# A change to a kernel

A Trainium2 kernel in raw Bass. Each change is traced through the code before it is run; then its result is given, and at the end why.

## The inputs

From the reference program:

~~~python
kernel_name = 'mk_perceiver_d1_seqx_r4_3489e7'
~~~

The reference program's inputs, by name, type and shape:

~~~text
x: float32 [32, 32, 512]
ctx_512: float32 [32, 257, 128]
L0_xattn_Wq: float32 [2048, 512]
L0_xattn_w_kc_q: float32 [16, 128, 384]
L0_xattn_w_kc_kv: float32 [16, 128, 128]
L0_xattn_W_qr: float32 [16, 384, 64]
L0_xattn_W_kr: float32 [16, 128, 64]
L0_xattn_Wo: float32 [512, 2048]
L0_attn_ln_w: float32 [512]
L0_attn_ln_b: float32 [512]
L0_attn_W_in: float32 [512, 2576]
L0_attn_dt_bias: float32 [16]
L0_attn_A_log: float32 [16]
L0_attn_D: float32 [16]
L0_attn_norm_w: float32 [1024]
L0_attn_W_out: float32 [1024, 512]
L0_attn_fc1_w: float32 [512, 2048]
L0_attn_fc1_b: float32 [2048]
L0_attn_fc2_w: float32 [2048, 512]
L0_attn_fc2_b: float32 [512]
L0_ffn_gate_weight: float32 [8, 512]
L0_ffn_gate_w: float32 [8, 352, 512]
L0_ffn_up_w: float32 [8, 352, 512]
L0_ffn_down_w: float32 [8, 512, 352]
L0_ffn_sh_gate_w: float32 [704, 512]
L0_ffn_sh_up_w: float32 [704, 512]
L0_ffn_sh_down_w: float32 [512, 704]
~~~

## The kernel

This version passes the check below. Parts that the changes do not touch are left out, as marked.

~~~python
from contextlib import ExitStack
import concourse.bass as bass
from concourse import mybir
F32 = mybir.dt.float32
F32R = mybir.dt.float32r
U32 = mybir.dt.uint32
ALU = mybir.AluOpType
ACT = mybir.ActivationFunctionType
AX_X = mybir.AxisListType.X
P = 128
B, S, D = 32, 32, 512
L = 257
TOK = B * S
TT = TOK // P
DC = D // P
# ... lines 16 to 20 left out
HS = H * S
# ... lines 22 to 30 left out
class Names:
    def __init__(self, nc, ctx, tag, side=None):
        self.nc, self.ctx, self.tag, self.side = nc, ctx, tag, side
    def sb(self, name, shape, dt=F32):
        return self.ctx.enter_context(self.nc.sbuf_tensor(f"{self.tag}_{name}", shape, dt, side=self.side))
    def sem(self, name):
        made = self.nc.alloc_semaphore(f"{self.tag}_{name}")
        SEMAPHORES.append(made)
        return made
class Parts:
    pass
# ... lines 42 to 47 left out
class Norm:
# ... lines 49 to 83 left out
    def low_part(self, v, t):
        toks = slice(t * P, (t + 1) * P)
        v.wait_ge(self.hi_done, t + 1)
        v.tensor_tensor(self.g["xT_lo"][:, :, toks], self.bank(t), self.g["xT_hi"][:, :, toks].bitcast(F32),
# ... lines 88 to 93 left out
    def late_rows(self, act, t):
        act.wait_ge(self.shifted, 1)
        act.activation(self.xn[:, t, :], self.g["x"][:, ORDER[t], :], ACT.Identity, bias=self.shift[:, t, :],
# ... lines 97 to 109 left out
    def high_part(self, act, t):
        act.wait_ge(self.transposed, t + 1)
        act.activation(self.g["xT_hi"][:, :, t * P:(t + 1) * P], self.bank(t), ACT.Copy).then_inc(self.hi_done, 1)
class AffineNorm:
    def __init__(self, n, g, first, once, twice, scaled):
        self.g, self.first, self.once, self.twice, self.scaled = g, first, once, twice, scaled
# ... lines 116 to 132 left out
    def rows(self, v, i, r):
# ... lines 134 to 137 left out
        out, done = ((self.once, self.first_done), (self.twice, self.normed))[r]
        v.tensor_scalar(out, self.g["x"][:, t, :], self.mv[:, t, 0:1], self.rstd[:, t, r:r + 1],
                        ALU.subtract, ALU.mult).then_inc(done, 1)
    def add(self, pool, i):
# ... lines 142 to 144 left out
        pool.tensor_tensor(self.g["x"][:, t, :], self.g["x"][:, t, :], self.once, ALU.add).then_inc(self.x_added, 1)
    def transpose(self, pe, i, bank):
        pe.wait_ge(self.normed, i + 1)
        for c in range(DC):
            m = pe.transpose(self.g["psum"][:, bank, c * P:(c + 1) * P], self.twice[:, c * P:(c + 1) * P], self.g["ident"][:])
        m.then_inc(self.transposed, 1)
    def scale(self, act, i, bank):
# ... lines 152 to 154 left out
        for c in range(DC):
            act.activation(self.scaled[:, c, :], self.g["psum"][:, bank, c * P:(c + 1) * P], ACT.Identity, scale=wb[:, 0, c:c + 1],
                           bias=wb[:, 1, c:c + 1]).then_inc(self.scaled_ok, 1)
    def high_part(self, act, i):
        act.wait_ge(self.scaled_ok, DC * (i + 1))
        act.activation(self.columns("xT_hi", i), self.scaled, ACT.Copy).then_inc(self.hi_done, 1)
    def low_part(self, e, i):
        e.wait_ge(self.hi_done, i + 1)
        e.tensor_tensor(self.columns("xT_lo", i), self.scaled, self.columns("xT_hi", i).bitcast(F32), ALU.subtract).then_inc(self.lo_done, 1)
class TileNorm(Norm):
# ... lines 165 to 187 left out
    def high_part(self, act, t):
        act.wait_ge(self.transposed, t + 1)
        act.activation(self.columns("xT_hi", t), self.bank(t), ACT.Copy).then_inc(self.hi_done, 1)
    def low_part(self, v, t):
        v.wait_ge(self.hi_done, t + 1)
        v.tensor_tensor(self.columns("xT_lo", t), self.bank(t), self.columns("xT_hi", t).bitcast(F32),
# ... lines 194 to 200 left out
def attention_operands(g):
    halves = [g["xT_hi"][:, c, :] for c in range(DC)] + [g["xT_lo"][:, c, :] for c in range(2)]
# ... lines 203 to 205 left out
def heads_programs(nc, d, g, q, G_hi, G_lo, rows, cols):
    psum, x, xT_hi, xT_lo, ident = g["psum"], g["x"], g["xT_hi"], g["xT_lo"], g["ident"]
# ... lines 208 to 210 left out
    with ExitStack() as ctx:
        n = Names(nc, ctx, "heads")
# ... lines 213 to 251 left out
        def gpsimd(pool):
            norm.prepare(pool)
            norm.root(pool, 0)
            pool.wait_ge(tables, 32)
            pool.wait_ge(g["tail_stored"], 16)
            for b in range(B):
                if b == 1:
                    norm.root(pool, 1)
                src, kvr = raws[b % RAW], kvx[:, b % KVB, 0, :, :]
                pool.wait_ge(raw_in[b % RAW], 16 * (b // RAW + 1))
                wait(pool, kv_out[b % KVB], 16 * (b // KVB))
                if b < KVB:
                    norm.wait_rows(pool, ORDER.index(TT - KVB + b))
                wait(pool, rot_sum, b)
                pool.tensor_tensor(kvr, src, cosb[:], ALU.mult).then_inc(rot_mid, 1)
                pool.tensor_tensor(turn[:, :, 0:64], src[:, :, 64:128], sinb[:, :, 0:64], ALU.mult).then_inc(rot_mid, 1)
                pool.tensor_tensor(turn[:, :, 64:128], src[:, :, 0:64], sinb[:, :, 64:128], ALU.mult).then_inc(rot_read, 1)
                pool.wait_ge(rot_mid, 2 * (b + 1))
                pool.wait_ge(rot_read, b + 1)
                pool.tensor_tensor(kvr, kvr, turn[:], ALU.add).then_inc(rot_sum, 1)
                pool.wait_ge(rot_sum, b + 1)
                if b % 2 == 0:
                    pool.wait_ge(tail_in[b // 2 % 2], 16 * (b // 4 + 1))
                pool.tensor_tensor(kvr, kvr, tailb[:, b // 2 % 2, b % 2:b % 2 + 1, :].to_broadcast([P, 2, P]),
                                   ALU.subtract).then_inc(rot, 1)
        def sync(sp):
# ... lines 278 to 291 left out
            def load_context(b):
                wait(sp, rot_read, b - RAW + 1)
                sp.dma_start(raws[b % RAW], d["ctx"][(b + KEPT) % B, 0:2 * P, :].rearrange("(c p) k -> p c k", p=P)).then_inc(raw_in[b % RAW], 16)
# ... lines 295 to 304 left out
            sp.dma_start(row, d["ctx"][:, L - 1, :]).then_inc(loaded, 16)
# ... lines 306 to 339 left out
        def tensor(pe):
# ... lines 341 to 360 left out
            def features(p, half):
# ... lines 362 to 366 left out
                for c in range(DC):
                    m = passes(pe, psum[:, RB + half, :], A_hi[:, c, :], A_lo[:, c, :], xT_hi[:, c, cols], xT_lo[:, c, cols],
# ... lines 369 to 391 left out
            def idle_turns(count):
                for _ in range(count):
# ... lines 394 to 575 left out
    made = Parts()
    made.gpsimd, made.sync, made.tensor, made.scalar, made.vector = gpsimd, sync, tensor, scalar, vector
    made.rot, made.kvT_ok, made.g_kept, made.kept, made.first_lo, made.first_q = rot, kvT_ok, g_kept, kept, first_lo, first_q
    return made
def attention_programs(nc, d, g, q, G_hi, G_lo, rows, cols, xT2_hi, xT2_lo, up, heads):
    psum, x, ident, tailT = g["psum"], g["x"], g["ident"], g["tailT"]
# ... lines 582 to 585 left out
    with ExitStack() as ctx:
        n = Names(nc, ctx, "att")
# ... lines 588 to 590 left out
        once, twice = (q[:, place_of(b), :] for b in (18, 19))
        scaled = q[:, place_of(9)::2, HS - P:HS]
        norm = AffineNorm(n, {**g, "xT_hi": xT2_hi, "xT_lo": xT2_lo}, 0, once, twice, scaled)
# ... lines 594 to 596 left out
        cT_lo = [n.sb("cT_lo", [P, H, P], F32R)[:], g["xT_lo"][:, 2:4, :].rearrange("p c (h k) -> p (c h) k", k=P)]
# ... lines 598 to 624 left out
        def sync(sp):
            kv_out = g["kv_out"]
            KVB = len(kv_out)
            sp.wait_ge(heads.rot, B)
            def load_columns(s):
                b = turn_of(s)
                sp.wait_ge(kv_out[b % KVB], 16 * (b // KVB + 1))
                if s > KEPT:
                    sp.wait_ge(kvT_ok, s - DONE)
                sp.dma_start(cols[:], d["kv_all"][b, :, LM:2 * LM]).then_inc(cols_in, 16)
            def load_rows(s):
                if s > KEPT:
                    sp.wait_ge(kv_ok, s)
                sp.dma_start(rows[:], d["kv_all"][turn_of(s), :, 0:LM]).then_inc(rows_in, 16)
            sp.dma_start(g["wb"][:], d["ln_wb"]).then_inc(wb_in, 16)
            load_columns(KEPT)
            load_rows(KEPT)
            load_columns(KEPT + 1)
            load_columns(KEPT + 2)
            for u in range(KVB):
                sp.wait_ge(kv_out[u], 16 * (B - KEPT) // KVB)
            sp.wait_ge(kv_ok, KEPT)
            sp.wait_ge(kvT_ok, KEPT - DONE)
            for t in range(2, TT):
                sp.dma_start(x[:, t, :], d["x"][t * P:(t + 1) * P, :]).then_inc(g["x_back"], 16)
            for s in range(KEPT + 1, B):
                load_rows(s)
                if s + 2 < B:
                    load_columns(s + 2)
            sp.wait_ge(q_ok, B - DONE)
            sp.dma_start(up.raw1[:], d["fc1"][0]).then_inc(up_in, 16)
# ... lines 656 to 757 left out
        def scalar(act):
# ... lines 759 to 769 left out
            def exponentials(b, i):
# ... lines 771 to 773 left out
                for j in (2 * i, 2 * i + 1):
                    act.activation(pr(b)[:, j, :], scores_of(b, i)[:, j % 2, :], ACT.Exp, bias=low[:, p, j:j + 1],
# ... lines 776 to 782 left out
            def context_hi(b):
# ... lines 784 to 786 left out
                act.activation(cT_hi[:, t % 2, :, u * S:(u + 1) * S], psum[:, CT, :].rearrange("p (h s) -> p h s", s=S),
                               ACT.Identity, bias=tailT[:, b:b + 1]).then_inc(c_hi_ok, 1)
# ... lines 789 to 811 left out
            act.activation(up.w1_hi[:, 0, :, :], up.raw1[:], ACT.Copy).then_inc(up_hi_ok, 1)
        def vector(v):
# ... lines 814 to 846 left out
            for s in range(B + 2 + BPT):
# ... lines 848 to 865 left out
                if s == B + 2 + BPT - 1:
                    v.wait_ge(up_hi_ok, 1)
                    v.tensor_tensor(up.w1_lo[:, 0, :, :], up.raw1[:], up.w1_hi[:, 0, :, :].bitcast(F32), ALU.subtract).then_inc(up_ok, 1)
# ... lines 869 to 873 left out
    made = Parts()
    made.gpsimd, made.sync, made.tensor, made.scalar, made.vector = gpsimd, sync, tensor, scalar, vector
    return made
def phase_opening(nc, heads, attention):
    with nc.Block() as block:
        @block.gpsimd
        def _(pool):
            heads.gpsimd(pool)
            attention.gpsimd(pool)
        @block.sync
        def _(sp):
            heads.sync(sp)
            attention.sync(sp)
        @block.tensor
        def _(pe):
            heads.tensor(pe)
            attention.tensor(pe)
        @block.scalar
        def _(act):
            heads.scalar(act)
            attention.scalar(act)
        @block.vector
        def _(v):
            heads.vector(v)
            attention.vector(v)
DI, HD, NST, NH, NX = 1024, 64, 64, 16, 4
REP = NH // NX
ZC = DI // P
FEATS = 2 * ZC + 2
# ... lines 903 to 906 left out
AHEAD = 2
def cum_rows(sp, cumd, to, cum_in, t):
    sp.dma_start(to.rearrange("p h t -> p (h t)"),
                 cumd[t, :, :, :].rearrange("b (o h) t -> b o (h t)", o=1).to_broadcast([BPT, S, NH * S])).then_inc(cum_in, 16)
def mask_sums(pool, sums, mask):
    return pool.tensor_tensor(sums, sums, mask[:].rearrange("p (o t) -> p o t", o=1).to_broadcast([P, NH, S]), ALU.add)
def argument(v, W, bias, t):
    return v.tensor_tensor(W[:, t, :, :], W[:, t, :, :],
                           bias[:, t, :].rearrange("p (h o) -> p h o", o=1).to_broadcast([P, NH, S]), ALU.add)
def scores(pe, g, front, t):
    feat, bank = front.feat, {0: 4, 1: 6}.get(t, 0)
    for m in range(2):
        for b in range(BPT):
            cols = slice(t * P + b * S, t * P + (b + 1) * S)
            for r in range(2):
                rows = slice(64 * r, 64 * (r + 1))
                i = pe.matmul(g["psum"][b * S:(b + 1) * S, bank + r, m * P:(m + 1) * P], feat[rows, B0 + m, cols],
                              feat[rows, C0 + REP * m:C0 + REP * (m + 1), cols], start=True, stop=True)
    i.then_inc(front.s_ready, 1)
def weigh(v, g, front, t):
    bank = {0: 4, 1: 6}.get(t, 0)
    v.wait_ge(front.s_ready, t + 1)
    w = front.W[:, t, :, :].rearrange("p (m r j) t -> p m r (j t)", m=2, r=2)
    v.tensor_tensor(w, g["psum"][:, bank:bank + 2, 0:HALF // 2].rearrange("p r (m q) -> p m r q", m=2), w,
# ... lines 931 to 937 stand in the diff
            k = 2 * m + r
            for b in range(BPT):
                rows = slice(b * S, (b + 1) * S)
                i = pe.matmul(g["psum"][64 * r:64 * (r + 1), y_bank(t) + b, m * P:(m + 1) * P],
                              front.xt[rows, t, k * HD:(k + 1) * HD], front.W[rows, t, REP * k:REP * (k + 1), :], start=True, stop=True)
    i.then_inc(front.y_ready, 1)
def gate(v, g, front, t):
    v.wait_ge(front.y_ready, t + 1)
    toks, bank = slice(t * P, (t + 1) * P), y_bank(t)
    v.tensor_tensor(front.y[:].rearrange("p c (b t) -> p b c t", b=BPT),
                    g["psum"][:, bank:bank + BPT, 0:ZC * S].rearrange("p b (c t) -> p b c t", t=S),
                    front.feat[:, Z0:Z0 + ZC, toks].rearrange("p c (b t) -> p b c t", b=BPT), ALU.mult).then_inc(front.y_ok, 1)
# ... lines 950 to 955 left out
def project_programs(nc, n, d, g, mlp, feat, xt, bias, cumd, front):
    psum, xT_hi, xT_lo, ident = g["psum"], g["xT_hi"], g["xT_lo"], g["ident"]
    XB, CM, TR = 4, 6, 4
    n = Names(nc, n.ctx, "proj")
    raw, w_hi, w_lo = mlp.raw1[:], mlp.w1_hi[:, 0, :, :], mlp.w1_lo[:, 0, :, :]
    slot = [slice(0, P), slice(P, 2 * P)]
    spare = feat[:, FEATS - 6:FEATS, :].rearrange("p f k -> p (f k)")
# ... lines 963 to 966 left out
    b2, wo_raw = mlp.raw2[:, 0, :], mlp.raw2[:, 1, :]
# ... lines 968 to 970 left out
    mag, u, w1, wm = (mlp.s1[:, 0, i * TT * NH:(i + 1) * TT * NH].rearrange("p (t h) -> p t h", h=NH) for i in range(4))
    cumT = mlp.s1[0:NH, :, :]
    loaded, w_hi_ok, w_ok, f_ready, f_kept = [n.sem("loaded0"), n.sem("loaded1")], n.sem("w_hi_ok"), n.sem("w_ok"), n.sem("f_ready"), n.sem("f_kept")
# ... lines 974 to 992 left out
    def sync(sp):
        def load(k, p):
            wait(sp, w_ok, k - 1)
            sp.dma_start(raw[:, :, slot[p]], d["w_feat"][k]).then_inc(loaded[p], 16)
        sp.wait_ge(mlp.w_ok, mlp.all_split)
        load(0, 0)
        load(1, 1)
        sp.dma_start(b2, d["fc2_b"]).then_inc(b2_in, 16)
        for k in range(2, FEATS):
            load(k, k % 2)
            if k == 6:
                sp.dma_start(wo_raw, d["w_out"][0]).then_inc(wo_in, 16)
            if k - 8 in range(1, ZC):
                sp.wait_ge(wo_ok, k - 8)
                sp.dma_start(wo_raw, d["w_out"][k - 8]).then_inc(wo_in, 16)
            if k == 7:
                sp.wait_ge(cumT_ok, 1)
                sp.dma_start(cumd.rearrange("a b h t -> h (a b) t"),
                             cumT.rearrange("h c (a t) -> h (c a) t", t=S)).then_inc(cum_stored, 16)
            if k == 9:
                sp.wait_ge(cum_stored, 16)
            if k - 9 in range(TT // 2):
                for t in (2 * (k - 9), 2 * (k - 9) + 1):
                    if t == TT - 1:
                        sp.wait_ge(zeroed, 16 * NT)
                    cum_rows(sp, cumd, W[:, t, :, :], cum_in[t], t)
    def gpsimd_first(pool):
        pool.memset(zeros, 0.0).then_inc(zero_set, 1)
    def gpsimd(pool):
        pool.wait_ge(b2_in, 16)
        pool.wait_ge(mlp.dn_ok, mlp.all_down)
        for t in range(TT):
            pool.tensor_tensor(g["x"][:, t, :], g["x"][:, t, :], b2, ALU.add).then_inc(x_plus, 1)
        pool.wait_ge(tables, 48)
        for t in range(TT):
            pool.wait_ge(cum_in[t], 16)
            mask_sums(pool, W[:, t, :, :], mask).then_inc(masked, 1)
        for t in range(AHEAD):
            add_skip(pool, front, t)
    def tensor(pe):
        def chunk(k, p):
            pe.wait_ge(w_ok, k + 1)
            for half in range(NHALF):
                bank = 2 * p + half
                if k == FEATS - 1 and half == 1:
                    pe.wait_ge(front.w_full, 1)
                    pe.wait_ge(front.w_ok, AHEAD)
                    outputs(pe, g, front, 0)
                wait(pe, f_kept, 2 * (k - 2) + half + 1)
                cols = slice(half * HALF, (half + 1) * HALF)
                for c in range(DC):
                    m = passes(pe, psum[:, bank, :], w_hi[:, c, slot[p]], w_lo[:, c, slot[p]],
                               xT_hi[:, c, cols], xT_lo[:, c, cols], c == 0, c == DC - 1)
                m.then_inc(f_ready, 1)
        def x_and_dt(t):
# ... lines 1048 to 1050 left out
            for c in range(DC):
                m = passes(pe, psum[:, XB + t % 2, 0:XD], xT_hi[:, c, toks], xT_lo[:, c, toks],
                           wx_hi[:, c, :], wx_lo[:, c, :], c == 0, c == DC - 1)
            m.then_inc(xd_ready, 1)
        pe.wait_ge(mlp.act_ok, mlp.all_up)
        for k in range(FEATS):
            chunk(k, k % 2)
            if k == 0:
                pe.wait_ge(mlp.dn_ok, mlp.all_down)
# ... lines 1060 to 1071 left out
            if k == 15:
# ... lines 1073 to 1075 left out
                for t in range(AHEAD):
                    scores(pe, g, front, t)
    def split_hi(act, k, p):
        act.wait_ge(loaded[p], 16 * (k // 2 + 1))
        wait(act, f_ready, 2 * (k - 1))
        act.activation(w_hi[:, :, slot[p]], raw[:, :, slot[p]], ACT.Copy).then_inc(w_hi_ok, 1)
    def scalar_first(act):
        act.wait_ge(mlp.dn_ready, mlp.all_down - TT)
# ... lines 1084 to 1087 left out
    def scalar(act):
        def keep(k, p):
            for half in range(NHALF):
                if k == FEATS - 1 and half == 1:
                    act.wait_ge(cum_stored, 16)
                    gated_hi(act, front, 0)
                act.wait_ge(f_ready, 2 * k + half + 1)
                act.activation(feat[:, k, half * HALF:(half + 1) * HALF], psum[:, 2 * p + half, :],
                               ACT.Silu if k >= Z0 else ACT.Copy).then_inc(f_kept, 1)
        for k in range(FEATS):
            keep(k, k % 2)
            if k + 2 < FEATS:
# ... lines 1100 to 1112 left out
            if k - 5 in range(ZC):
                c = k - 5
                if c == 0:
                    act.wait_ge(tables, 48)
                    act.wait_ge(mlp.dn_ready, mlp.all_down)
# ... lines 1118 to 1132 left out
    def vector(v):
# ... lines 1134 to 1138 left out
        def keep_dt(t):
# ... lines 1140 to 1143 left out
            v.tensor_copy(xt[:, t, :], psum[:, XB + t % 2, 0:NX * HD]).then_inc(xt_kept, 1)
# ... lines 1145 to 1162 left out
        def keep_cum():
# ... lines 1164 to 1167 left out
            v.tensor_tensor(bias[:], lndt[:], sums, ALU.subtract).then_inc(cum_ok, 1)
        for t in range(TT):
            keep_dt(t)
        for k in range(2, FEATS):
# ... lines 1172 to 1181 left out
            if k - 10 in range(TT // 2):
                for t in (2 * (k - 10), 2 * (k - 10) + 1):
# ... lines 1184 to 1186 left out
                    argument(v, W, bias, t).then_inc(arg_ok, 1)
        for t in range(AHEAD):
            v.wait_ge(e_ok, t + 1)
            weigh(v, g, front, t)
        v.wait_ge(x_plus, TT)
        v.wait_ge(f_kept, 2 * FEATS - 1)
        gate(v, g, front, 0)
# ... lines 1194 to 1199 stand in the diff
    made = [n.sb("y", [P, ZC, P])] + [n.sb(f"{k}{u}", [P, ZC, P], F32R) for u in range(2) for k in ("y_hi", "y_lo")]
    return made[0], made[1::2], made[2::2]
def scan_programs(nc, ctx, far, d, g, feat, xt, front):
    psum, x = g["psum"], g["x"]
    SB, OB = 0, 6
    wo_hi, wo_lo, W, norm = front.wo_hi, front.wo_lo, front.W, far.norm
    n = Names(nc, ctx, "scan")
    ones = far.sb("ones", [P, 2])
    power, ms, rs = far.sb("sum_power", [P, 1]), far.sb("ms", [P, 2]), far.sb("rs", [P, 2])
    gated_tiles(n)
# ... lines 1210 to 1219 left out
    def gpsimd(pool):
        pool.memset(power[:], -0.5).then_inc(set_up, 1)
        pool.memset(ones[:], 1.0).then_inc(set_up, 1)
        pool.memset(norm.power[:], -0.5).then_inc(set_up, 1)
        def fold(t):
            pool.wait_ge(sq_ok, t + 1)
            pool.tensor_tensor(sq[:, 0:4, :], sq[:, 0:4, :], sq[:, 4:8, :], ALU.add).then_inc(fold1, 1)
            pool.wait_ge(fold1, t + 1)
            pool.tensor_tensor(sq[:, 0:2, :], sq[:, 0:2, :], sq[:, 2:4, :], ALU.add).then_inc(fold2, 1)
            pool.wait_ge(fold2, t + 1)
            wait(pool, ss_ready, t)
            pool.tensor_tensor(folded[:], sq[:, 0, :], sq[:, 1, :], ALU.add).then_inc(folded_ok, 1)
        def root(t):
            pool.wait_ge(ms_ok, t + 1)
            wait(pool, o_ok, t - 1)
            pool.tensor_tensor(rs[:, t % 2:t % 2 + 1], ms[:, t % 2:t % 2 + 1], power[:], ALU.pow).then_inc(rs_ok, 1)
        pool.wait_ge(set_up, 3)
        for t in range(TT):
            if t >= LAG:
                norm.root(pool, t - LAG)
            if AHEAD <= t + 1 < TT:
                add_skip(pool, front, t + 1)
            fold(t)
            if t:
                root(t - 1)
        norm.root(pool, TT - 3)
        root(TT - 1)
        norm.root(pool, TT - 2)
        norm.root(pool, TT - 1)
    def scalar(act):
        for t in range(TT):
            if t:
                wait(act, o_ready, t - 1)
                gated_hi(act, front, t)
            wait(act, folded_ok, t)
            act.activation(sq[:], y[:], ACT.Square).then_inc(sq_ok, 1)
            if t >= LAG:
                norm.high_part(act, t - LAG)
# ... lines 1258 to 1266 left out
    def mean_square(v, t):
        v.wait_ge(ss_ready, t + 1)
        wait(v, rs_ok, t - 1)
        v.tensor_scalar(ms[:, t % 2:t % 2 + 1], psum[:, YB, HT // 2:HT // 2 + 1], 1.0 / DI, EPS, ALU.mult, ALU.add).then_inc(ms_ok, 1)
    def vector(v):
        def gated_lo(t):
            v.wait_ge(yhi_ok, t + 1)
            v.tensor_tensor(y_lo[t % 2][:], y[:], y_hi[t % 2][:].bitcast(F32), ALU.subtract).then_inc(ylo_ok, 1)
        for t in range(TT):
            if t:
                v.wait_ge(sq_ok, t)
                v.wait_ge(ylo_ok, t)
                gate(v, g, front, t)
            if AHEAD <= t + 1 < TT:
                weigh(v, g, front, t + 1)
            if t >= 2:
                add_to_x(v, t - 2)
            if t >= LAG:
                norm.rows(v, t - LAG)
            gated_lo(t)
            if t >= 2:
                statistics(v, t - 2)
                norm.aggregate(v, t - 2)
            if t >= 1:
                mean_square(v, t - 1)
            if t >= LAG:
                norm.low_part(v, t - LAG)
    def tensor(pe):
        def next_scores(t):
            wait(pe, w_ok, t)
            wait(pe, norm.lo_done, t - LAG - 1)
            scores(pe, g, front, t)
# ... lines 1299 to 1307 left out
        def squares(t):
            pe.wait_ge(folded_ok, t + 1)
            pe.wait_ge(y_ok, min(t + 2, TT))
            wait(pe, ms_ok, t)
            pe.matmul(psum[:, YB, HT // 2:HT // 2 + 2], folded[:], ones[:], start=True, stop=True).then_inc(ss_ready, 1)
        for t in range(TT + 1):
            if t == 1:
                pe.wait_ge(set_up, 2)
            if 0 < t < TT:
                pe.wait_ge(w_full, t + 1)
                pe.wait_ge(y_ok, t)
                wait(pe, ms_ok, t - 1)
                outputs(pe, g, front, t)
            if AHEAD <= t + 1 < TT:
                next_scores(t + 1)
            if t:
                project(t - 1, 0)
                squares(t - 1)
            if t >= LAG:
                pe.wait_ge(w_ok, min(t + 2, TT))
                norm.transpose_tile(pe, t - LAG)
            if t:
                project(t - 1, 1)
    made = Parts()
    made.gpsimd, made.scalar, made.vector, made.tensor = gpsimd, scalar, vector, tensor
    made.add_to_x, made.statistics, made.mean_square = add_to_x, statistics, mean_square
# ... lines 1334 to 1340 stand in the diff
    with ExitStack() as ctx:
        n = Names(nc, ctx, "mlp")
        raw1, w1_hi, w1_lo = up.raw1, up.w1_hi, up.w1_lo
        raw2 = n.sb("raw2", [P, MC, D])
# ... lines 1345 to 1356 left out
        norm = AffineNorm(n, g, TT - 1, *norm_rows)
        BANK = 7
        own = Parts()
        own.raw1, own.raw2, own.w1_hi, own.w1_lo, own.h_hi, own.s1 = raw1, raw2, w1_hi, w1_lo, h_hi, s1
# ... lines 1361 to 1367 stand in the diff
            return isinstance(k, int) and k == 0
        def loop(e, group):
            group(0, 0)
            group(1, 1)
            with e.Fori(1, groups // 2 - 1) as i:
                group(2 * i, 0)
# ... lines 1374 to 1381 stand in the diff
                sp.dma_start(raw1[:], d["fc1"][k]).then_inc(in1, 16)
                sp.dma_start(raw2[:], d["fc2"][k]).then_inc(in2, 16)
            sp.dma_start(raw2[:], d["fc2"][0]).then_inc(in2, 16)
            sp.dma_start(raw1[:], d["fc1"][1]).then_inc(in1, 16)
            after.sync_first(sp)
            sp.wait_ge(w_ok, 1)
            sp.dma_start(raw2[:], d["fc2"][1]).then_inc(in2, 16)
            for k in range(2, groups):
# ... lines 1390 to 1403 stand in the diff
                    act.wait_ge(in1, 16 * k)
                    act.activation(w1_hi[:, p, :, :], raw1[:], ACT.Copy).then_inc(w_hi_ok, 1)
                act.wait_ge(in2, 16 * (k + 1))
                act.activation(w2_hi[:, p, :, :], raw2[:], ACT.Copy).then_inc(w_hi_ok, 1)
            def half_step(k, p, half):
                for c in range(MC):
                    m = half * MC + c
                    act.wait_ge(up_ready, U * k + m + 1)
                    wait(act, h_ok, U * k + m - 1)
                    act.wait_ge(side_ok, k + 1)
                    act.activation(s1[:, m % 2, :], psum[:, UP + m % 4, :], ACT.Gelu_apprx_tanh,
                                   bias=side[:, p, c:c + 1]).then_inc(act_ok, 1)
                    act.wait_ge(act_ok, U * k + m + 1)
                    if c == 0 and not is_first(k):
                        act.wait_ge(dn_ready, TT * (k - 1) + (half + 1) * (TT // 2))
                    act.activation(h_hi[:, c, half * HALF:(half + 1) * HALF], s1[:, m % 2, :], ACT.Copy).then_inc(hhi_ok, 1)
            def group(k, p):
                half_step(k, p, 0)
                if not is_last(k):
                    split(k + 1, 1 - p)
                else:
                    after.scalar_first(act)
                half_step(k, p, 1)
            norm.scale(act, 0, BANK)
            norm.high_part(act, 0)
# ... lines 1429 to 1436 stand in the diff
                wait(v, act_ok, U * (k - 1))
                v.tensor_copy(side[:, p, :], b_all[:, bass.ds(k, 1), :]).then_inc(side_ok, 1)
                if not is_first(k):
                    v.wait_ge(w_hi_ok, NWS * k)
# ... lines 1441 to 1453 left out
            def group(k, p):
# ... lines 1455 to 1457 left out
                else:
                    after.vector_first(v)
# ... lines 1460 to 1463 left out
            norm.aggregate(v, 0)
            for i in range(2):
                norm.rows(v, 0, i)
            norm.low_part(v, 0)
# ... lines 1468 to 1475 stand in the diff
                for half in range(NHALF):
                    if is_first(k) and half == NHALF - 1:
                        pe.wait_ge(norm.lo_done, 1)
                    cols = slice(half * HALF, (half + 1) * HALF)
                    for c in range(MC):
                        m = half * MC + c
                        wait(pe, act_ok, U * k + m - 3)
                        for dc in range(DC):
                            last = passes(pe, psum[:, UP + m % 4, :], w1_hi[:, p, dc, c * P:(c + 1) * P],
                                          w1_lo[:, p, dc, c * P:(c + 1) * P], xT_hi[:, dc, cols], xT_lo[:, dc, cols],
                                          dc == 0, dc == DC - 1)
                        last.then_inc(up_ready, 1)
                        if is_first(k) and m == 0:
                            norm.transpose(pe, 0, BANK)
                if is_first(k):
                    pe.wait_ge(w_ok, 1)
                for t in range(TT):
                    pe.wait_ge(h_ok, U * k + (MC if t < TT // 2 else U))
                    wait(pe, dn_ok, TT * k + t - 3)
                    toks = slice(t * P, (t + 1) * P)
                    for c in range(MC):
                        last = passes(pe, psum[:, DN + t % 4, :], h_hi[:, c, toks], h_lo[:, c, toks], w2_hi[:, p, c, :],
                                      w2_lo[:, p, c, :], c == 0, c == MC - 1)
# ... lines 1499 to 1504 stand in the diff
NC = len(WD)
SLOTS = P
NT = (TOP * TOK + NE * (SLOTS - 1)) // SLOTS
EXT = TOK // SLOTS
NW, RING = 3, 3
def far_route(far):
    gw = far.sb("gw", [P, DC, NE])
    gw_hi, gw_lo = far.sb("gw_hi", [P, DC, NE], F32R), far.sb("gw_lo", [P, DC, NE], F32R)
    before = far.sb("before", [P, NE, NE])
    steps_of = far.sb("steps_of", [P, NE, EXT])
    tile_no = far.sb("tile_no", [P, NT, NE])
    earlier = far.sb("earlier", [P, 2, P])
    return gw, gw_hi, gw_lo, before, steps_of, tile_no, earlier
def route_programs(n, far, d, g):
    psum, xT_hi, xT_lo = g["psum"], g["xT_hi"], g["xT_lo"]
    LTB, LB = 4, 6
    gw, gw_hi, gw_lo, before, steps_of, tile_no, earlier = far.route
# ... lines 1522 to 1539 left out
    def sync(sp):
        for dst, src in ((gw, "gate_weight"), (before, "before"), (steps_of, "steps_of"), (tile_no, "tile_no"), (earlier, "earlier")):
            sp.dma_start(dst[:], d[src]).then_inc(loaded, 16)
    def tensor_first(pe, half):
        pe.wait_ge(split, 2)
        cols = slice(half * HALF, (half + 1) * HALF)
        for c in range(DC):
            m = passes(pe, psum[0:NE, LTB + half, :], gw_hi[:, c, :], gw_lo[:, c, :], xT_hi[:, c, cols], xT_lo[:, c, cols],
# ... lines 1548 to 1562 left out
    def gpsimd(pool):
        pool.memset(counted[0][:, 0, :], 0.0)
        pool.memset(counted[0][:, TT + 1, :], 0.0).then_inc(pads, 1)
        for i in range(1, 3):
            pool.memset(counted[i][:, 0:2 ** i, :], 0.0).then_inc(pads, 1)
# ... lines 1568 to 1570 left out
    def scalar(act):
        act.wait_ge(chain, 2)
        act.activation(lg[:], lg[:], ACT.Exp).then_inc(exp_ok, 1)
# ... lines 1574 to 1663 left out
    made = Parts()
    made.tensor_first, made.scalar_first, made.vector_first = tensor_first, scalar_first, vector_first
    made.tensor_logits, made.tensor_places = tensor_logits, tensor_places
    made.sync, made.gpsimd, made.scalar, made.vector = sync, gpsimd, scalar, vector
    made.order, made.free_at, made.slot, made.weight = order, free_at, slot, weight
    made.tables_ok, made.slot_ok, made.weight_ok = tables_ok, slot_ok, weight_ok
    return made
def far_tensors(nc, ctx, g):
    far = Names(nc, ctx, "far", side="right")
    far.rows = far.sb("rows", [P, TT, D])
# ... lines 1674 to 1680 stand in the diff
    LAST = NE + 1
    XR, YR = 4, 4
    with ExitStack() as ctx:
        n = Names(nc, ctx, "moe")
        xT_hi, xT_lo = n.sb("xT_hi", [P, DC, TOK], F32R), n.sb("xT_lo", [P, DC, TOK], F32R)
        g["xT_hi"], g["xT_lo"] = xT_hi, xT_lo
        raw1, raw2 = far.raw1, far.raw2
# ... lines 1688 to 1692 left out
        rows, passed = far.rows, n.sb("passed", [P, 1])
# ... lines 1694 to 1696 left out
        g_ready, s_ok, u_ready, h_ok = S_("g_ready"), S_("s_ok"), S_("u_ready"), S_("h_ok")
        ht_ready, hhi_ok, hlo_ok, dn_ready, y_ok = S_("ht_ready"), S_("hhi_ok"), S_("hlo_ok"), S_("dn_ready"), S_("y_ok")
        scattered, x_in = S_("scattered"), [S_(f"x_in{i}") for i in range(XR)]
        xt_ready, xhi_ok, xlo_ok = S_("xt_ready"), S_("xhi_ok"), S_("xlo_ok")
        y_stored, back, added, stored = [S_(f"y_stored{i}") for i in range(YR)], [S_(f"back{i}") for i in range(TT)], S_("added"), S_("stored")
# ... lines 1702 to 1708 stand in the diff
            return XB if j == STEPS - 1 else HB
        def hidden(j):
            if j == STEPS - 1:
                return tT_hi[:, 0, 0:NC, :], tT_lo[:, 0, 0:NC, :]
# ... lines 1713 to 1722 left out
            else:
                e.wait_ge(w_ok, NW * (k - 1) + i + 1)
        def piece_in(e, k, i):
            if i < 2:
# ... lines 1727 to 1734 stand in the diff
                    if k:
                        piece_free(sp, k - 1, i)
                    sp.dma_start(raw1[:, i, :, :], d[name][e]).then_inc(in1[i], 16)
                if k:
# ... lines 1739 to 1744 stand in the diff
            load(2)
            sp.wait_ge(scattered, 16 * TOP * TT)
            for r in range(XR):
                sp.dma_start(x_rows(r), slot_tile("slot_rows", r)).then_inc(x_in[r], 16)
            for k in range(3, LAST + 1):
                load(k)
            for t in range(TT):
                sp.wait_ge(y_ok, TT + NT + t + 1)
# ... lines 1753 to 1760 stand in the diff
                    piece_in(pool, k, i)
                    if i < 2:
                        pool.tensor_copy(w1_hi[:, u, i, :, :], raw1[:, i, :, :]).then_inc(w_hi_ok, 1)
                    else:
# ... lines 1765 to 1773 left out
                        pool.tensor_tensor(w2_lo[0:WD[2], u, 2, :], raw2[0:WD[2], 2, :], w2_hi[0:WD[2], u, 2, :].bitcast(F32),
                                           ALU.subtract).then_inc(w_ok, 1)
                for i in range(NW):
                    high(i)
# ... lines 1778 to 1783 stand in the diff
            for i in range(TOP):
                pool.wait_ge(route.slot_ok, i + 1)
                for t in range(TT):
                    pool.indirect_dma_start(d["slot_rows"], bass.IndirectOffsetOnAxis(ap=route.slot[:, i, t:t + 1], axis=0),
# ... lines 1788 to 1800 left out
            pool.wait_ge(xt_ready, NT)
            for t in range(TT):
                for i in range(TOP):
                    r = (TOP * t + i) % TT
# ... lines 1805 to 1812 stand in the diff
                    return [a[:, (j - TT) % 2, :, :] for a in (tT_hi, tT_lo)]
                t = j % TT if j < TT else j - TT - NT
                return [a[:, :, t * P:(t + 1) * P] for a in (xT_hi, xT_lo)]
            def find_weights(j):
# ... lines 1817 to 1848 left out
            def up(j):
# ... lines 1850 to 1881 left out
            scan.tensor(pe)
            pe.wait_ge(scan.o_ok, TT - 1)
            norm.transpose_tile(pe, TT - 2)
            route.tensor_first(pe, 0)
            pe.wait_ge(scan.ms_ok, TT)
            gate(0)
            norm.transpose_tile(pe, TT - 1)
            up(0)
            pe.wait_ge(norm.lo_done, TT)
            route.tensor_first(pe, 1)
            pe.wait_ge(scan.o_ok, TT)
            turn_hidden(0)
            for j in range(STEPS):
# ... lines 1895 to 1898 left out
                if j + 1 < STEPS:
                    up(j + 1)
                if j == 1:
                    route.tensor_places(pe)
# ... lines 1903 to 1910 stand in the diff
                act.activation(s[:], psum[:, GB + j % 2, 0:FE], ACT.Silu).then_inc(s_ok, 1)
            def hidden_hi(j):
                act.wait_ge(ht_ready, j + 1)
                if j < STEPS - 1:
# ... lines 1915 to 1933 left out
            scan.scalar(act)
# ... lines 1935 to 1938 left out
            act.wait_ge(scan.o_ready, TT)
# ... lines 1940 to 1945 left out
            for j in range(STEPS):
# ... lines 1947 to 1956 left out
                if j == NW:
                    split(1, NW - 1)
                if routed(j + 2):
                    r = j + 2 - TT
# ... lines 1961 to 1968 stand in the diff
                wait(v, ht_ready, j)
                v.tensor_tensor(h[:], s[:], psum[:, UB + j % 2, 0:FE], ALU.mult).then_inc(h_ok, 1)
            def hidden_lo(j):
                v.wait_ge(hhi_ok, j + 1)
# ... lines 1973 to 2008 left out
            scan.vector(v)
            route.vector_first(v)
            scan.add_to_x(v, TT - 2)
            norm.rows(v, TT - 3)
            split(0, 0)
            scan.statistics(v, TT - 2)
            norm.aggregate(v, TT - 2)
            scan.mean_square(v, TT - 1)
# ... lines 2017 to 2019 left out
            scan.add_to_x(v, TT - 1)
            scan.statistics(v, TT - 1)
# ... lines 2022 to 2031 left out
            for j in range(STEPS):
# ... lines 2033 to 2054 left out
                    v.wait_ge(y_ok, j)
                    for t in back_at[j - TT - NT]:
                        add_back(t)
                if j == STEPS - 2:
                    add_back(TT - 1, (1,))
# ... lines 2060 to 2065 stand in the diff
    up = Parts()
    up.w1_hi, up.w1_lo = m.sb("w1_hi", [P, 2, DC, MC * P], F32R), m.sb("w1_lo", [P, 2, DC, MC * P], F32R)
    up.raw1 = m.sb("raw1", [P, DC, MC * P])
    return xT_hi, xT_lo, up
def phase_rest(nc, d, g, edge, xT2_hi, xT2_lo, up):
    kept = ExitStack()
    with ExitStack() as mix:
        a = Names(nc, mix, "mix")
        feat = a.sb("feat", [P, FEATS, TOK])
        xt, bias = a.sb("xt", [P, TT, NX * HD]), a.sb("bias", [P, TT, NH])
        front = Parts()
        front.wo_hi, front.wo_lo = a.sb("wo_hi", [P, ZC, D], F32R), a.sb("wo_lo", [P, ZC, D], F32R)
        front.nw, front.mask = a.sb("nw", [P, ZC]), a.sb("mask", [P, S])
# ... lines 2079 to 2081 left out
        front.W, front.skip, front.feat = a.sb("W", [P, TT, NH, S]), a.sb("skip", [P, NH, S]), feat
        front.xt = xt
        front.s_ready, front.w_ok, front.w_full = a.sem("s_ready"), a.sem("w_ok"), a.sem("w_full")
        front.y_ready, front.y_ok, front.yhi_ok = a.sem("y_ready"), a.sem("y_ok"), a.sem("yhi_ok")
        with ExitStack() as early:
            front.y, front.y_hi, front.y_lo = gated_tiles(Names(nc, early, "gated"))
# ... lines 2088 to 2103 stand in the diff
    def chunk_k(a):
        return a.reshape(DC, P, -1).transpose(1, 0, 2)
    w_in = w["L0_attn_W_in"]
    o = np.cumsum([0, DI, NX * HD, NX * NST, DI, NH])
    z, xb, bp, cp, dtw = (w_in[:, o[i]:o[i + 1]] for i in range(5))
# ... lines 2109 to 2131 left out
        "before": np.tile((np.arange(NE)[None, :] < np.arange(NE)[:, None]).astype(f32)[None], (P, 1, 1)),
# ... lines 2133 to 2143 left out
def build(nc, d):
    SEMAPHORES.clear()
    with ExitStack() as top:
# ... lines 2147 to 2150 left out
        g = {"psum": top.enter_context(nc.psum_tensor("psum", [P, 8, 512], F32)),
# ... lines 2152 to 2158 left out
        with ExitStack() as ctx:
            xT2_hi, xT2_lo, up = second_columns(nc, ctx, "second")
        with ExitStack() as ctx:
            a = Names(nc, ctx, "q")
            q = Names(nc, ctx, "queries", side="right").sb("q", [P, B, HS])
            G_hi, G_lo = a.sb("G_hi", [P, H * D], F32R), a.sb("G_lo", [P, H * D], F32R)
            rows, cols = a.sb("rows", [P, 2 * P]), a.sb("cols", [P, 2 * P])
            with ExitStack() as inner:
                m = Names(nc, inner, "first")
                g["xT_hi"], g["xT_lo"] = m.sb("xT_hi", [P, DC, TOK], F32R), m.sb("xT_lo", [P, DC, TOK], F32R)
                heads = heads_programs(nc, d, g, q, G_hi, G_lo, rows, cols)
                attention = attention_programs(nc, d, g, q, G_hi, G_lo, rows, cols, xT2_hi, xT2_lo, up, heads)
                phase_opening(nc, heads, attention)
        clear_semaphores(nc)
        phase_rest(nc, d, g, edge, xT2_hi, xT2_lo, up)
def kernel(**inputs):
# ... lines 2175 to 2183 left out
    t = {
        "x": w["x"].reshape(TOK, D),
        "ctx": w["ctx_512"],
# ... lines 2187 to 2207 left out
~~~

## The check

Each version is built for the chip and then run in the instruction-level simulator with its race detector on. The run must end, and the outputs must be finite and agree with the reference within bounds. A version can fail by a data race, a semaphore race, a deadlock, NaN or inf, wrong values, a read of memory that it has not written, or a refusal by the build. The simulator fills memory that was never written with NaN and refuses most reads of bytes that still belong to an earlier tile.

## Change 1, to the kernel above

~~~diff
--- before.py
+++ after.py
@@ -931,7 +931,7 @@
                     ALU.mult).then_inc(front.w_ok, 1)
 YB, HT = 2, NH * S
 def y_bank(t):
-    return YB + 2 if t == 0 else YB
+    return YB + 2 if t < AHEAD else YB
 def outputs(pe, g, front, t):
     for m in range(2):
         for r in range(2):
@@ -1194,6 +1194,7 @@
     made = Parts()
     made.sync_first, made.scalar_first, made.vector_first = sync_first, scalar_first, vector_first
     made.gpsimd_first, made.zero_slots = gpsimd_first, zero_slots
+    made.f_ready, made.f_kept = f_ready, f_kept
     made.sync, made.gpsimd, made.tensor, made.scalar, made.vector = sync, gpsimd, tensor, scalar, vector
     return made
 def gated_tiles(n):
@@ -1334,7 +1335,7 @@
     made.o_ready, made.o_ok, made.ms_ok = o_ready, o_ok, ms_ok
     return made
 MG, MC = 8, 2
-def phase_mlp(nc, d, g, front, up, norm_rows, make_after):
+def mlp_programs(nc, d, g, front, up, norm_rows, make_after):
     psum, x, xT_hi, xT_lo = g["psum"], g["x"], g["xT_hi"], g["xT_lo"]
     F, groups = MC * P, MG
     UP, DN = 0, 4
@@ -1361,7 +1362,6 @@
         own.w_ok, own.act_ok, own.dn_ready, own.dn_ok = w_ok, act_ok, dn_ready, dn_ok
         own.all_split, own.all_up, own.all_down = NWS * groups - 1, U * groups, TT * groups
         after = make_after(n, own)
-        block = ctx.enter_context(nc.Block())
         def is_last(k):
             return isinstance(k, int) and k == groups - 1
         def is_first(k):
@@ -1374,8 +1374,7 @@
                 group(2 * i + 1, 1)
             group(groups - 2, 0)
             group(groups - 1, 1)
-        @block.sync
-        def _(sp):
+        def sync(sp):
             sp.dma_start(b_all[:], d["fc1_b"]).then_inc(bias_in, 16)
             def load(k):
                 wait(sp, w_ok, NWS * k - 1)
@@ -1390,14 +1389,12 @@
                 load(k)
                 after.zero_slots(sp, k - 2, groups - 2)
             after.sync(sp)
-        @block.gpsimd
-        def _(pool):
+        def gpsimd(pool):
             after.gpsimd_first(pool)
             norm.root(pool, 0)
             norm.add(pool, 0)
             after.gpsimd(pool)
-        @block.scalar
-        def _(act):
+        def scalar(act):
             def split(k, p):
                 wait(act, dn_ready, TT * (k - 1))
                 if not is_first(k):
@@ -1429,8 +1426,7 @@
             split(0, 0)
             loop(act, group)
             after.scalar(act)
-        @block.vector
-        def _(v):
+        def vector(v):
             def split(k, p):
                 if is_first(k):
                     v.wait_ge(bias_in, 16)
@@ -1468,8 +1464,7 @@
             split(0, 0)
             loop(v, group)
             after.vector(v)
-        @block.tensor
-        def _(pe):
+        def tensor(pe):
             def group(k, p):
                 if not is_first(k):
                     pe.wait_ge(w_ok, NWS * (k + 1) - 1)
@@ -1499,6 +1494,10 @@
                     last.then_inc(dn_ready, 1)
             loop(pe, group)
             after.tensor(pe)
+        made = Parts()
+        made.sync, made.gpsimd, made.scalar, made.vector, made.tensor = sync, gpsimd, scalar, vector, tensor
+        made.f_ready, made.f_kept = after.f_ready, after.f_kept
+        return made
 NE, NG, FE, NSH, TOP = 8, 4, 352, 2, 2
 NEX = NE + NSH
 WD = [P, P, FE - 2 * P]
@@ -1674,7 +1673,7 @@
     far.raw1, far.raw2 = far.sb("raw1", [P, 2, DC, FE]), far.sb("raw2", [P, NC, D])
     far.norm = TileNorm(far, g, far.rows)
     return far
-def phase_experts(nc, d, g, far, scan):
+def experts_programs(nc, d, g, far, scan, mixed):
     psum, x = g["psum"], g["x"]
     GB, UB, DB, XB, HB = 0, 2, 4, 6, 7
     STEPS = TT + NT + TT
@@ -1702,7 +1701,6 @@
         passes_done = S_("passes_done")
         norm = far.norm
         route = route_programs(n, far, d, g)
-        block = ctx.enter_context(nc.Block())
         def routed(j):
             return TT <= j < TT + NT
         def hidden_bank(j):
@@ -1727,8 +1725,7 @@
                 e.wait_ge(in1[i], 16 * (k + 1))
             else:
                 e.wait_ge(in2, 32 * (k + 1))
-        @block.sync
-        def _(sp):
+        def sync(sp):
             def load(k):
                 e = {0: 0, LAST: 1}.get(k, NSH + k - 1)
                 for i, name in enumerate(("eg", "eu")):
@@ -1739,6 +1736,7 @@
                     piece_free(sp, k - 1, 2)
                 sp.dma_start(raw2[:, 0:2, :], d["ed"][e, 0:2 * P, :].rearrange("(c p) k -> p c k", p=P)).then_inc(in2, 16)
                 sp.dma_start(raw2[0:WD[2], 2, :], d["ed"][e, 2 * P:FE, :]).then_inc(in2, 16)
+            sp.wait_ge(mixed.f_ready, 2 * FEATS)
             route.sync(sp)
             load(0)
             load(1)
@@ -1753,8 +1751,7 @@
                 sp.wait_ge(added, TOP * (t + 1))
                 sp.dma_start(d["out"][t * P:(t + 1) * P, :], x[:, t, :]).then_inc(stored, 16)
             sp.wait_ge(stored, 16 * TT)
-        @block.gpsimd
-        def _(pool):
+        def gpsimd(pool):
             def split(k):
                 u = k % RING
                 def high(i):
@@ -1778,6 +1775,7 @@
                     if i:
                         low(i - 1)
                 low(NW - 1)
+            pool.wait_ge(mixed.f_ready, 2 * FEATS)
             scan.gpsimd(pool)
             route.gpsimd(pool)
             pool.wait_ge(norm.normed, TT)
@@ -1805,8 +1803,7 @@
                     wait(pool, added, TOP * t + i - TT + 1)
                     pool.indirect_dma_start(rows[:, r, :], None, d["slot_out"],
                                             bass.IndirectOffsetOnAxis(ap=route.slot[:, i, t:t + 1], axis=0)).then_inc(back[r], 16)
-        @block.tensor
-        def _(pe):
+        def tensor(pe):
             place = {}
             def tokens(j):
                 if routed(j):
@@ -1903,8 +1900,7 @@
                 if routed(j + 2):
                     turn_rows(j + 2 - TT)
                 down(j)
-        @block.scalar
-        def _(act):
+        def scalar(act):
             def gated(j):
                 act.wait_ge(g_ready, j + 1)
                 wait(act, h_ok, j)
@@ -1961,8 +1957,7 @@
                     rows_hi(r)
                     if r + XR < NT:
                         load_rows(r + XR)
-        @block.vector
-        def _(v):
+        def vector(v):
             def product(j):
                 v.wait_ge(s_ok, j + 1)
                 v.wait_ge(u_ready, j + 1)
@@ -2060,6 +2055,9 @@
                     hidden_lo(STEPS - 1)
                 if j:
                     keep_results(j)
+        made = Parts()
+        made.sync, made.gpsimd, made.scalar, made.vector, made.tensor = sync, gpsimd, scalar, vector, tensor
+        return made
 def second_columns(nc, ctx, tag):
     m = Names(nc, ctx, tag, side="right")
     xT_hi, xT_lo = m.sb("xT_hi", [P, DC, TOK], F32R), m.sb("xT_lo", [P, DC, TOK], F32R)
@@ -2088,16 +2086,37 @@
         cumd = nc.dram_tensor("cum_rows", [TT, BPT, NH, S], F32, kind="Internal").ap()
         with ExitStack() as inner:
             second_columns(nc, inner, "kept")
-            g["xT_hi"], g["xT_lo"] = xT2_hi, xT2_lo
+            mixed_g = {**g, "xT_hi": xT2_hi, "xT_lo": xT2_lo}
             once, twice, scaled = (feat[:, 0, i * D:(i + 1) * D] if i < 2 else feat[:, 1, 0:D] for i in range(3))
-            phase_mlp(nc, d, g, front, up, norm_rows=(once, twice, scaled.rearrange("p (c k) -> p c k", k=P)),
-                      make_after=lambda n, mlp: project_programs(nc, n, d, g, mlp, feat, xt, bias, cumd, front))
+            mixed = mlp_programs(nc, d, mixed_g, front, up, norm_rows=(once, twice, scaled.rearrange("p (c k) -> p c k", k=P)),
+                                 make_after=lambda n, mlp: project_programs(nc, n, d, mixed_g, mlp, feat, xt, bias, cumd, front))
         edge.close()
         far = far_tensors(nc, kept, g)
         far.route = far_route(far)
         scan = scan_programs(nc, mix, far, d, g, feat, xt, front)
-    phase_experts(nc, d, g, far, scan)
+    experts = experts_programs(nc, d, g, far, scan, mixed)
     kept.close()
+    with nc.Block() as block:
+        @block.gpsimd
+        def _(pool):
+            mixed.gpsimd(pool)
+            experts.gpsimd(pool)
+        @block.sync
+        def _(sp):
+            mixed.sync(sp)
+            experts.sync(sp)
+        @block.tensor
+        def _(pe):
+            mixed.tensor(pe)
+            experts.tensor(pe)
+        @block.scalar
+        def _(act):
+            mixed.scalar(act)
+            experts.scalar(act)
+        @block.vector
+        def _(v):
+            mixed.vector(v)
+            experts.vector(v)
 def more_layout(w):
     import numpy as np
     f32 = np.float32
~~~

### Trace

1. The diff, in order.
 - `y_bank`: tile 1 moves from PSUM banks 2,3 to 4,5.
 - `project_programs` exports `f_ready` and `f_kept`.
 - `phase_mlp` becomes `mlp_programs`: five plain functions, no Block, and it returns them.
 - `phase_experts` becomes `experts_programs` with the argument `mixed`. Its Block is dropped, and sync and gpsimd open with `wait_ge(mixed.f_ready, 2 * FEATS)`.
 - `phase_rest` builds `mixed_g`, then runs mixed followed by experts per engine in one Block, after all the SBUF contexts have closed.
 - What goes away is the join of all engines between the last projection chunk and the scan.

2. Names. The functions now run late, when `g["xT_hi"]` already points at the `moe` tensors. Does mixed code see the wrong columns? `mixed_g = {**g, "xT_hi": xT2_hi, ...}` is a separate dictionary, passed both to `mlp_programs` and to the lambda, so `AffineNorm.columns` reads xT2. `TileNorm` in `far` holds the original `g`, into which `experts_programs` puts the new tensors. Closed contexts do not stop emission: `attention_programs` also returns functions out of its own `with`. `after.f_ready` exists through the added line. The exported `f_kept` has no printed reader in experts.

3. Constants. FEATS = 2*8+2 = 18. `f_ready` rises by one per half, two halves per chunk, so it ends at 36 = `2 * FEATS`. The wait is reachable and means that PE has completed the last chunk.

4. Bank for tile 1. `outputs(1)` now writes banks 4,5. Bank 4 held scores of tile 0 and then `outputs(0)`. Can it overwrite an unread result? At t=1 the scan does `pe.wait_ge(y_ok, t)`, that is 1, and `gate(0)` raises y_ok after reading 4,5. `gate` computes its bank by the same `y_bank`, so tile 1 is read from 4,5. The next use of 2,3 is `outputs(2)` after y_ok 2. Scores of tile 1 stand in 6,7, untouched by this.

5. Banks 0 to 3 against ScalarE's last `keep` reads, which were closed by the Block end before. Chunk 16 uses banks 0,1 (f_kept 33 and 34); chunk 17 uses 2,3 (35 and 36). PE itself has waited only for 2*(17-2)+1+1 = 32.
 - `next_scores(2)` writes banks 0,1 at t=1. It follows the wait for y_ok 1. Vector reaches `gate(0)` only past `v.wait_ge(f_kept, 2 * FEATS - 1)` = 35, so chunk 16 is kept. Closed.
 - `squares(0)` writes bank 2, columns 256 and 257. It has y_ok 2 and folded_ok 1; bank 2 was kept at f_kept 35. Closed.
 - `outputs(2)` writes 2,3. Bank 3 needs f_kept 36, which nobody waits for by name. y_ok 2 comes from `gate(1)`, which waits `sq_ok` 1; that Square is issued on ScalarE after `keep(17)`. The Trainium skill's PSUM page says the ScalarE queue is strict FIFO, so the Square follows the bank 3 read. With the old y_bank, `outputs(1)` would have hit bank 3 with only f_kept 35 known; the bank move removes that case.

6. Feature columns of the last half. `gate(4)` is the first to read `feat[:, 17, 512:]`, written by the f_kept 36 activation. It waits sq_ok 4, again behind that activation in ScalarE order. `gate(0)` to `gate(3)` read only columns 0 to 511, covered by 35.

7. `weigh(2)` reads W of tile 2. Project waits e_ok only for tiles 0 and 1. Is the exponential of tile 2 ordered? In the scan it stands at t=1 after `gate(1)`, behind sq_ok 1, so all of mixed's ScalarE code is earlier. The exact place of the exponentials is left out, but any place in mixed's ScalarE program precedes this Square.

8. Right-side memory. `far` (rows 16384 bytes, raw1 11264, raw2 6144, small tables) reuses what xT2 and `up` gave back. First writers on sync and Pool: sync loads of route tables and raw1/raw2, and Pool memsets of `power`, `ones`, `norm.power`. Both queues first wait f_ready 36. Last readers of xT2, w_hi and w_lo are PE matmuls, finished then. `raw` is read by the splits that feed w_ok, which `chunk(17)` waits for. The VectorE write of `ms` follows ss_ready from PE, which follows folded_ok from Pool. Closed.

9. Left-side memory. Scan's gated tiles `y` and `y_hi0` reuse the MLP tiles (raw2 with b2 and wo_raw, s1 with cumT).
 - b2 is read by Pool; `gate(0)` waits `x_plus` TT before y_ok 1.
 - cumT is read by a DMA; ScalarE does `act.wait_ge(cum_stored, 16)` before `gated_hi(0)`.
 - wo_raw is split for steps ending at k = 12 on ScalarE and k = 14 on VectorE, before `keep(17)`.
 - The first new writers are ScalarE's Square into sq, after `gated_hi(0)`, which depends on y_ok, and `gated_lo(0)` behind yhi_ok 1. VectorE's own statistics reads are earlier in its queue and lead to cum_ok.
 The sources of some project tables are in left-out lines and are not decided here.

10. Zeroed slots. The DMAs that zero `slot_rows` are waited for by sync before the cumulative rows of tile 7. Pool waits `cum_in[7]` before masking, so its later scatter is ordered behind them.

11. `moe` tiles lie over `mix` (xT_hi over feat). Their writes during the scan were already in one block with the scan's reads. Mixed's reads are older still: PE's by queue and y_ok, ScalarE's by its queue and sq_ok. Does tile t's `high_part` cross mixed's feat writes? It runs at t >= LAG on ScalarE after `keep`, and its wait on `transposed` leads back through `normed` to VectorE's wait on `sq_ok`, raised by a Square issued after `keep`.

12. Deadlock. Sync and Pool wait f_ready 36; PE reaches it after w_full 1, raised by Pool's `add_skip` in mixed, which stands before Pool's wait. Mixed sync also finishes its loads before its wait. `set_up` comes from Pool after 36, and PE needs it only at scan t=1. No cycle.

13. Forecast. The riskiest new access is `outputs(2)` into bank 3 against the last ScalarE keep; it is closed by `v.wait_ge(sq_ok, t)` in front of `gate(1)`. The next is far memory, closed by the two f_ready waits. What remains is aliasing in left-out lines. The version is expected to pass.

Verdict before the run: it passes the check (chance of passing: 77 in 100).

### Result

The version failed with a data race.

~~~text
PsumBankConflict: PSUM bank conflict (core 0): DVE READ(psum) and the earlier PE WRITE(psum) both use PSUM bank 6, partitions 0-31, and nothing orders them: the earlier instruction is PE instruction #3169 and engine DVE is only synchronized with PE instructions through #3148.
Prior Instruction I-7900 :  PE Matmult out=[dt.float32@psum_set+3072:[[4096, 128], [1, 512]]] in=[dt.float32r@mix_wo_lo_set+512:[[4096, 128], [1, 512]], dt.float32r@gated_y_hi0_set+128:[[1024, 128], [1, 128]]] start_tensor_calc=False stop_tensor_calc=False tile_size=(128, 128) tile_position=(0, 0) 
Current Instruction I-13967 : DVE TensorTensor wait:S[mix_y_ready]>=2 out=[dt.float32@gated_y_set:[[1024, 128], [32, 4], [128, 8], [1, 32]]] in=[dt.float32@psum_set+2048:[[4096, 128], [512, 4], [1, 256]], dt.float32@mix_feat_set+10368:[[18432, 128], [32, 4], [1024, 8], [1, 32]]] op=AluOpType.mult  update:S[mix_y_ok]++1
~~~

## Trying a fix

The later access is VectorE's multiply in `gate(1)`, `mix_y_ready` >= 2. It reads from psum element 2048, four banks of 512: banks 4 to 7. The earlier PE matmul #3169 writes element 3072, bank 6, with `wo_lo` and `y_hi0`: `project(0, 0)`, OB = 6. VectorE knows PE only through #3148, the end of `outputs(1)`. PE issues that projection without waiting for y_ok 2. Step 4 counted two banks per tile; `y_bank` names the first of four. `t < AHEAD` set this off. Tile 1 must return to banks 2 to 5, clear of bank 6. Bank 3 then needs the last `keep`, f_kept 36, which the removed Block end supplied; a PE wait restores it. Holding `project(0, 0)` until y_ok 2 would also separate them, but adds a dependence on `gate(1)`.

~~~diff
--- before.py
+++ after.py
@@ -932,5 +932,5 @@
 YB, HT = 2, NH * S
 def y_bank(t):
-    return YB + 2 if t < AHEAD else YB
+    return YB + 2 if t == 0 else YB
 def outputs(pe, g, front, t):
     for m in range(2):
@@ -1877,4 +1877,5 @@
                                c == 0, c == NC - 1)
                 m.then_inc(dn_ready, 1)
+            pe.wait_ge(mixed.f_kept, 2 * FEATS)
             scan.tensor(pe)
             pe.wait_ge(scan.o_ok, TT - 1)
~~~

`gate(1)` now reads banks 2 to 5 while the projection writes bank 6, and f_kept 36 orders the ScalarE reads of banks 2 and 3 before `outputs(1)`. The count is reachable: the last `keep` needs f_ready 36 and y_ok 1, both produced without any scan matmul, so no cycle arises. Banks 4 and 5 are released by y_ok 1. The remaining risk is a later reuse of SBUF that the first failure hid, in left-out lines. Chance of passing: 83 in 100.

The patched version passed the check.

The run confirms that moving tile 1 back to banks 2 to 5 and waiting for f_kept 36 passes; the patched version was not run on a chip. It cures the fault. It gives up the changed `y_bank` line and `outputs(1)` overlapping the last `keep`; the single Block stays. Neither hunk was tested alone. That `project(0, 0)` waits for no y_ok 2 follows from the report, since its write came before the multiply that raises y_ok to 2; that `gated_hi(0)` needs y_ok 1 rests on left-out lines.

## Why change 1 failed

Two engines may not use one PSUM bank and partitions with nothing ordering them; this is the rule that the check applies. Before the change, tile 1's banks lay clear of `OB`, and the Block end closed the last `keep` reads.

The fault could also give wrong results on hardware. The Trainium skill's PSUM page says that two engines in one bank and quadrant of partitions at the same time raise `PSUM_COLLISION` and that the colliding read mostly returns wrong data. A projection that lands first overwrites tile 1's results in bank 6.

The trace in hindsight. Step 4 went wrong, after step 1 had set the error down: "moves from PSUM banks 2,3 to 4,5". The loop `for b in range(BPT)` in `outputs` was printed, and so was the slice `bank:bank + BPT` in `gate`.

Step 4's "Scores of tile 1 stand in 6,7, untouched by this" is false. `outputs(0)` also takes 4 to 7, so it overwrites them already before `outputs(1)` does. This is safe because PE waits `front.w_ok` for `AHEAD`, raised by `weigh` for tile 1, before `outputs(0)`. Step 4's "The next use of 2,3 is `outputs(2)`" is also false, since `squares(0)` writes bank 2 first, as step 5 lists. No step set `OB = 6` beside the new range, though `project(t - 1, 0)` is printed right after `outputs` and `next_scores`.

Step 5 treats `outputs(2)` as banks 2,3 where it takes 2 to 5; its ordering through sq_ok still holds. It rightly saw that the old map would reach bank 3 with only f_kept 35 known, the gap that the PE wait in the patched version closes, but counted the move as pure gain. Step 13 named the bank 3 access of `outputs(2)` as riskiest and missed bank 6.

To carry over. When a change moves a PSUM result to another start bank, count every bank that the writer's loop and the reader's slice span, and compare the range with the banks of every other access, on any engine, that is ordered neither before the write nor after the read.
